# A change to a kernel

A Trainium2 kernel in raw Bass. Each change is traced through the code before it is run; then its result is given, and at the end why.

## The inputs

The reference program's inputs, by name, type and shape:

~~~text
x: float32 [32, 64, 128]
ctx_1024: float32 [32, 64, 128]
fside_BxSx3_0: float32 [32, 64, 3]
L0_attn_gain: float32 []
L0_attn_w_q: float32 [128, 128]
L0_attn_w_k: float32 [128, 128]
L0_attn_w_v: float32 [128, 128]
L0_attn_w_o: float32 [128, 128]
L0_xattn_Wq: float32 [128, 128]
L0_xattn_bq: float32 [128]
L0_xattn_Wk: float32 [128, 128]
L0_xattn_bk: float32 [128]
L0_xattn_Wv: float32 [128, 128]
L0_xattn_bv: float32 [128]
L0_xattn_Wo: float32 [128, 128]
L0_xattn_bo: float32 [128]
L0_ffn_w_gate: int32 [384, 128]
L0_ffn_w_up: int32 [384, 128]
L0_ffn_w_down: int32 [128, 384]
L1_attn_w_q: float32 [128, 128]
L1_attn_s_q: float32 []
L1_attn_b_q: float32 [128]
L1_attn_w_k: float32 [128, 128]
L1_attn_s_k: float32 []
L1_attn_b_k: float32 [128]
L1_attn_w_v: float32 [128, 128]
L1_attn_s_v: float32 []
L1_attn_b_v: float32 [128]
L1_attn_w_o: float32 [128, 128]
L1_attn_s_o: float32 []
L1_attn_b_o: float32 [128]
L1_xattn_Wq: float32 [128, 128]
L1_xattn_bq: float32 [128]
L1_xattn_Wk: float32 [128, 128]
L1_xattn_bk: float32 [128]
L1_xattn_Wv: float32 [128, 128]
L1_xattn_bv: float32 [128]
L1_xattn_Wo: float32 [128, 128]
L1_xattn_bo: float32 [128]
L1_xattn_P: float32 [16, 16]
L1_ffn_w_gate: float32 [384, 128]
L1_ffn_w_up: float32 [384, 128]
L1_ffn_w_down: float32 [128, 384]
L2_attn_w_attn: float32 [128, 384]
L2_attn_w_proj: float32 [128, 128]
L2_xattn_ln_m_g: float32 [128]
L2_xattn_ln_m_b: float32 [128]
L2_xattn_ln_l_g: float32 [128]
L2_xattn_ln_l_b: float32 [128]
L2_xattn_Wq: float32 [128, 1024]
L2_xattn_Wkv: float32 [128, 2048]
L2_xattn_Wout: float32 [1024, 128]
L2_ffn_base_w: float32 [128, 128]
L2_ffn_base_b: float32 [128]
L2_ffn_lora_A: float32 [8, 128, 16]
L2_ffn_lora_B: float32 [8, 16, 128]
L2_ffn_router_w: float32 [8, 128]
L2_ffn_router_b: float32 [8]
L3_attn_Wq: float32 [128, 128]
L3_attn_Wk: float32 [128, 128]
L3_attn_Wv: float32 [128, 128]
L3_attn_conv_q: float32 [128, 4]
L3_attn_conv_k: float32 [128, 4]
L3_attn_conv_v: float32 [128, 4]
L3_attn_Wb: float32 [128, 4]
L3_attn_fir_s: float32 [128, 3]
L3_attn_fir_m: float32 [128, 15]
L3_attn_fir_l: float32 [128, 64]
L3_attn_gW1: float32 [2688, 256]
L3_attn_gb1: float32 [256]
L3_attn_gW2: float32 [256, 20]
L3_attn_gb2: float32 [20]
L3_attn_log_tau: float32 [4]
L3_attn_eps_logit: float32 [4, 5]
L3_attn_norm_w: float32 [32]
L3_attn_Wo: float32 [128, 128]
L3_xattn_Wq: float32 [128, 128]
L3_xattn_bq: float32 [128]
L3_xattn_Wk: float32 [128, 128]
L3_xattn_bk: float32 [128]
L3_xattn_Wv: float32 [128, 128]
L3_xattn_bv: float32 [128]
L3_xattn_Wo: float32 [128, 128]
L3_xattn_bo: float32 [128]
L3_ffn_router_w: float32 [128, 8]
L3_ffn_w1: float32 [8, 128, 128]
L3_ffn_w2: float32 [8, 128, 128]
L3_ffn_shared_gate_up: float32 [128, 256]
L3_ffn_shared_down: float32 [128, 128]
L3_ffn_shared_gate_w: float32 [128, 1]
~~~

## The kernel

This version passes the check below. Parts that the changes do not touch are left out, as marked.

~~~python
from contextlib import ExitStack
import numpy as np
import concourse.bass as bass
from concourse import mybir
ALU = mybir.AluOpType
ACT = mybir.ActivationFunctionType
AX = mybir.AxisListType.X
F32 = mybir.dt.float32
I32 = mybir.dt.int32
P = 128
SEQ = 64
B = 32
NTOK = B * SEQ
NT = NTOK // P
NS = 2
TS = 2
ST = TS * P
SQ = ST // SEQ
NITER = NT // (NS * TS)
H, HD = 16, 8
GR = 4
H2, D2 = 16, 64
KV2 = 2 * SEQ
# ... lines 24 to 27 left out
PERIODS = np.geomspace(0.01, 1.0, 4).astype(np.float32)
INV_FREQ = (2.0 * np.pi / PERIODS).astype(np.float32)
PI_A, PI_B = 6.28125, 0.0019340515136718750
PI_C = float(2 * np.pi - PI_A - PI_B)
def constants():
    i = np.arange(P)[:, None]
    j = np.arange(P)[None, :]
    c = {}
    c["ident"] = (i == j)
    h, f = np.arange(2 * 32)[None, :] // 32, np.arange(2 * 32)[None, :] % 32
    c["key_sums"] = (i // 64 == f // 16) & ((f // HD) % 2 == h)
    c["causal"] = (i % SEQ <= j % SEQ)
    c["within"] = (i % SEQ <= np.arange(SEQ)[None, :])
    i64, j64 = i % 64, np.arange(64)[None, :]
# ... lines 42 to 45 left out
    c["halves"] = ((i // 32) % 2 == np.arange(2)[None, :])
    c["ident32"] = (i % 32 == np.arange(32)[None, :])
    c["head_bias"] = np.where(i // HD == j // HD, 0.0, -1e30)
    c["parity"] = ((i // HD) % 2 == np.arange(2)[None, :])
    c["pair"] = ((i // (2 * HD)) % 2 == np.arange(2)[None, :])
    c["headsel"] = (i // 32 == np.arange(4)[None, :])
    d = np.arange(P) % HD
    rows = np.arange(8)[:, None]
    c["sin_sel"] = np.pad(np.where(rows == d % 4, np.where(d < 4, -1.0, 1.0), 0.0), ((0, P - 8), (0, 0)))
    c["cos_sel"] = np.pad((rows - 4 == d % 4) * 1.0, ((0, P - 8), (0, 0)))
    k = np.arange(156)[None, :]
# ... lines 57 to 62 stand in the diff
    c["half_pi"] = np.full((P, 1), np.pi / 2)
    c["one_row"] = np.ones((P, P))
    return {n: np.ascontiguousarray(a, dtype=np.float32) for n, a in c.items()}
def offsets(widths):
    at, n = {}, 0
    for name, w in widths:
        at[name] = (n, w)
        n += w
    return at, n
CONST_W = [(n, a.shape[1]) for n, a in constants().items()]
A_W = [("L0a_gain", 1)] + [(f"L0x_{n}", w) for n, w in (("Wq", P), ("Wk", P), ("Wv", P), ("Wo", P), ("bq", 1),
# ... lines 74 to 76 left out
      [(f"L1x_{n}", w) for n, w in (("Wq", P), ("Wk", P), ("Wv", P), ("Wo", P), ("bq", 1), ("bk", 1), ("bv", 1),
       ("bo", P), ("P", H))]
# ... lines 79 to 97 left out
    def up(self, name=None):
        self.n += 1
        if name:
            assert name not in self.made, name
            self.made[name] = self.n
        return self.sem, 1
    def at(self, name):
        return self.sem, self.known[self.label, name] if self.known else 1
    def now(self):
        return self.sem, self.n
# ... lines 108 to 113 left out
def bc(ap, axis, n):
    u = ap.unsqueeze(axis)
    shape = list(u.shape)
    shape[axis] = n
    return u.to_broadcast(shape)
# ... lines 119 to 127 left out
def decoder(nc, x, ctx_in, coords, const_d, aw_d, raw_d, intw_d, cw_d, stat_d, fd_d, out, known):
    es = ExitStack()
    with es:
        def sb(name, shape, dt=F32):
            return es.enter_context(nc.sbuf_tensor(name, shape, dt))
        def sem(name):
            return es.enter_context(nc.semaphore(name))
        X = sb("X", [P, NT, P])
        CT = sb("CT", [P, NTOK])
        CN = sb("CN", [P, NTOK])
        ROT = sb("ROT", [P, 2, NTOK])
        XT = ROT[:, 0, :]
        CC = sb("CC", [P, NCONST])
        PA = sb("PA", [P, NFD])
# ... lines 142 to 145 left out
        WC = sb("WC", [P, NCW])
        G1S = sb("G1S", [P, 256])
        AR = sb("AR", [P, NS, ARENA])
        MASKS = sb("MASKS", [P, 24])
        SM = sb("SM", [P, 64])
        PR5 = sb("PR5", [P, 44])
        PS = [es.enter_context(nc.psum_tensor(f"PS{s}", [P, 4, 512], F32)) for s in range(NS)]
        T, A, V, G, S = nc.tensor, nc.scalar, nc.vector, nc.gpsimd, nc.sync
        engine_names = ("pe", "act", "dve", "pool")
        main = Stream([sem(f"{e}_main") for e in engine_names], "main", known)
        streams = [Stream([sem(f"{e}_stream{s}") for e in engine_names], s, known)
                   for s in range(NS)]
        pair = Stream([sem(f"{e}_pair") for e in engine_names], "pair", known)
        SC = sb("SC", [P, NS, 640])
        for s, st in enumerate(streams):
            st.s, st.ps, st.ar = s, PS[s], AR[:, s, :]
            st.x = sb(f"x{s}", [P, TS, P])
            st.xn = sb(f"xn{s}", [P, TS, P])
            st.xb = sb(f"xb{s}", [P, TS, P])
            st.xt = sb(f"xt{s}", [P, ST])
            st.ct = sb(f"ct{s}", [P, ST])
# ... lines 167 to 173 stand in the diff
        small = {}
        o = NAW + 22 * P
        for name, w in (("bn6", 6 * NT), ("mv2", 2 * NT), ("rstd", NT), ("s9", 36), ("r9", 36), ("th", 4 * NT),
                        ("nn", 4 * NT), ("sc8", 8 * NT)):
            small[name] = PA[:, o:o + w]
            o += w
        assert o <= NFD
        bn6, mv2, th, nn, sc8 = (small[n].rearrange("p (t k) -> p t k", t=NT) for n in ("bn6", "mv2", "th", "nn", "sc8"))
        rstd, s9, r9 = (small[n] for n in ("rstd", "s9", "r9"))
        AM = sb("AM", [P, 16])
        SCB = sb("SCB", [P, 16])
        top = sb("top", [1, 1])
        def cc(name):
            o, w = CONST[name]
            return CC[:, o:o + w]
# ... lines 189 to 194 left out
        ident = cc("ident")
# ... lines 196 to 233 left out
        def vector_prologue():
# ... lines 235 to 243 left out
            V.tensor_reduce(s9[:, :], w9, AX, ALU.max, apply_absolute_value=True).then_inc(*v.up())
            V.wait_ge(*v.now())
            V.tensor_scalar(s9[:, :], s9[:, :], float(1 / 7.0), 1e-12, ALU.mult, ALU.max).then_inc(*v.up())
            V.wait_ge(*a.at("l0a.squares"))
            V.tensor_reduce(SM[:, 0:4], sq4, AX, ALU.add).then_inc(*v.up("l0a.sums"))
# ... lines 249 to 253 left out
            V.tensor_scalar(q9, q9, RND, RND, ALU.add, ALU.subtract).then_inc(*v.up())
# ... lines 255 to 269 left out
            for t in range(NT):
                V.tensor_scalar(cnt[:, t, :], ctok[:, t, :], mv2[:, t, 0:1], rstd[:, t:t + 1], ALU.subtract,
# ... lines 272 to 274 left out
            V.tensor_scalar(L0F[:, :, :], iw, float(np.float32(1.0 / 127.0)), None, ALU.mult).then_inc(*v.up())
            V.wait_ge(fs_there, 16)
            for n in range(4):
                V.tensor_scalar(th[:, :, n], fs[:, :, n % 3], float(INV_FREQ[n]), None, ALU.mult).then_inc(*v.up())
            V.wait_ge(*v.now())
            V.tensor_scalar(L0F[:, 6:9, :], L0F[:, 6:9, :], 0.5, None, ALU.mult).then_inc(*v.up())
            V.tensor_scalar(nn[:, :, :], th[:, :, :], float(1 / (2 * np.pi)), RND, ALU.mult, ALU.add).then_inc(*v.up())
            V.wait_ge(*v.now())
            V.tensor_scalar(nn[:, :, :], nn[:, :, :], RND, None, ALU.subtract).then_inc(*v.up())
# ... lines 284 to 292 left out
        def vector_masks(o, w, name, scaled):
            v = main.dve
            for k, (bias, scale, mask) in enumerate((("bq", "sq", "parity"), ("bk", "sk", "pair"))):
                for h in range(2):
                    c, mk = o + 4 * k + 2 * h, cc(mask)[:, h:h + 1]
                    if scaled:
                        V.tensor_tensor(MASKS[:, c:c + 1], mk, w(f"{name}_{scale}"), ALU.mult).then_inc(*v.up())
                    else:
                        V.tensor_copy(MASKS[:, c:c + 1], mk).then_inc(*v.up())
                    V.tensor_tensor(MASKS[:, c + 1:c + 2], mk, w(f"{name}_{bias}"), ALU.mult).then_inc(*v.up())
        def pool_prologue():
            v, g = main.dve, main.pool
            for st in streams:
                G.memset(st.vo[:, :, :, :, :], 0.0).then_inc(*g.up())
                for c in range(2):
# ... lines 308 to 313 stand in the diff
            G.wait_ge(*g.now())
            G.tensor_tensor(rstd[:, :], rstd[:, :], bc(cc("half_neg")[:, 0], 1, NT), ALU.pow).then_inc(*g.up("ctx.rstd"))
            G.wait_ge(*v.at("l0a.sums"))
            G.tensor_scalar(SM[:, 4:8], SM[:, 0:4], 1.0 / P, None, ALU.mult).then_inc(*g.up())
            G.wait_ge(*g.now())
            G.tensor_tensor(SM[:, 8:12], SM[:, 4:8], bc(cc("half_pos")[:, 0], 1, 4), ALU.pow).then_inc(*g.up("l0a.norms"))
        def tensor_prologue():
            p, a, v = main.pe, main.act, main.dve
            T.wait_ge(ctx_there, 16)
            T.wait_ge(cc_there, 16)
            for k in range(4):
                if k >= 2:
                    T.wait_ge(*a.at(f"ctx.columns{k - 2}"))
                for j in range(4):
                    m = T.transpose(PS[k % 2][:, 0, j * P:(j + 1) * P], ctok[:, 4 * k + j, :], ident)
# ... lines 329 to 331 left out
            for w in range(9):
                m = T.transpose(PS[1][:, 1 + w // 4, (w % 4) * P:(w % 4 + 1) * P], q9t[:, w, :], ident)
            m.then_inc(*p.up("l1f.weights_t"))
            T.wait_ge(*v.at("l0a.weights"))
            for w in range(4):
                m = T.transpose(PS[0][:, 1, w * P:(w + 1) * P], sq4[:, w, :], ident)
            m.then_inc(*p.up("l0a.weights_t"))
            T.wait_ge(*v.at("ctx.normed"))
            for k in range(4, 8):
                T.wait_ge(*a.at(f"ctx.columns{k - 2}"))
                for j in range(4):
                    m = T.transpose(PS[k % 2][:, 0, j * P:(j + 1) * P], cnt[:, 4 * (k - 4) + j, :], ident)
                m.then_inc(*p.up(f"ctx.columns{k}"))
            T.wait_ge(stat_there, 16)
            for n in range(20):
                m = T.matmul(PS[0][0:80, 2, 0:256], lhsT=cc("statsel")[:, 76 - 4 * n:156 - 4 * n],
                             rhs=stat[:, 256 * n:256 * n + 256], start=(n == 0), stop=(n == 19))
            m.then_inc(*p.up("gate.sums"))
        def scalar_prologue():
# ... lines 351 to 353 left out
            for k in range(4):
                A.wait_ge(*p.at(f"ctx.columns{k}"))
                A.copy(CT[:, 4 * k * P:4 * (k + 1) * P], PS[k % 2][:, 0, :]).then_inc(*a.up(f"ctx.columns{k}"))
# ... lines 357 to 362 left out
            A.copy(L0A[:, :, :], PS[0][:, 1, :].rearrange("p (w d) -> p w d", d=P)).then_inc(*a.up())
            for k in range(4, 8):
                A.wait_ge(*p.at(f"ctx.columns{k}"))
                A.copy(CN[:, 4 * (k - 4) * P:4 * (k - 3) * P], PS[k % 2][:, 0, :]).then_inc(*a.up(f"ctx.columns{k}"))
# ... lines 367 to 371 left out
            A.activation(sc8[:, :, 4:8], nn[:, :, :], ACT.Sin, scale=-1.0, bias=cc("half_pi")).then_inc(*a.up())
            A.wait_ge(*p.at("gate.sums"))
            A.copy(G1S[0:80, :], PS[0][0:80, 2, 0:256]).then_inc(*a.up())
# ... lines 375 to 379 left out
        def vector_norm(st, k):
# ... lines 381 to 389 left out
            for j in range(TS):
                V.tensor_scalar(st.xn[:, j, :], st.x[:, j, :], st.mv[:, j, 0:1], st.sc[:, 2 + j:3 + j], ALU.subtract,
                                ALU.mult).then_inc(*v.up(f"{k}.xn{j}"))
            yield
        def pool_norm(st, k, factor=1.0, eps=1e-5):
            g = st.pool
            G.wait_ge(*st.dve.at(f"{k}.var1"))
            G.tensor_scalar(st.sc[:, 0:TS], st.mv[:, :, 1], factor, eps, ALU.mult, ALU.add).then_inc(*g.up())
            G.wait_ge(*g.now())
            G.tensor_tensor(st.sc[:, 2:2 + TS], st.sc[:, 0:TS], cc("half_neg")[:, 0:TS], ALU.pow).then_inc(
# ... lines 400 to 402 left out
        def keep_clock(st, bank, first, second):
            for _ in range(second if st.s else first):
                T.matmul(st.ps[:, bank, 0:ST], lhsT=ident, rhs=CC[:, 0:ST], start=True, stop=True)
        def tensor_norm(st, k, early=()):
# ... lines 407 to 412 left out
            for j in range(TS):
                m = T.transpose(st.ps[:, 0, j * P:(j + 1) * P], st.xn[:, j, :], ident)
            m.then_inc(*st.pe.up(f"{k}.xt"))
            yield
        def scalar_norm(st, k, early=()):
# ... lines 418 to 421 left out
            A.copy(st.xt[:, :], st.ps[:, 0, 0:ST]).then_inc(*st.act.up(f"{k}.xt"))
            yield
        def tensor_values(st, k, src, weight, bank):
            w4_ = weight.rearrange("p (r g n) -> p r g n", r=GR, g=2)
            for q in range(SQ):
                for g in range(2):
                    m = T.matmul(st.ps[64 * g:64 * g + 64, bank, q * SEQ:(q + 1) * SEQ],
                                 lhsT=src[:, q * SEQ:(q + 1) * SEQ], rhs=w4_[:, :, g, :], start=True, stop=True)
            m.then_inc(*st.pe.up(f"{k}.values"))
        def scalar_values(st, k, bank):
            A.wait_ge(*st.pe.at(f"{k}.values"))
            for g in range(2):
                rows = slice(64 * g, 64 * g + 64)
# ... lines 435 to 479 stand in the diff
            out_ = st.ps[:, 0, 0:TS * H * (HD + 1)].rearrange("p (j r c h k) -> p j r c h k", j=TS, r=GR, c=2, h=2)
            vo = st.vo[:, :, :, :, :].rearrange("p (q r) c h k -> p q r c h k", q=SQ)
            for h in range(2):
                for q in range(SQ):
                    o = (r * SQ + q) * P + SEQ * h
                    rows = slice(64 * (q % 2), 64 * (q % 2) + 64)
                    m = T.matmul(out_[rows, q // 2, r, :, h, :], lhsT=AT[:, o:o + SEQ], rhs=vo[:, q, r, :, h, :],
# ... lines 487 to 500 stand in the diff
            if eps:
                V.tensor_scalar(rec, sums, eps, None, ALU.add).then_inc(*v.up())
                V.wait_ge(*v.now())
                V.reciprocal(rec, rec).then_inc(*v.up())
            else:
                V.reciprocal(rec, sums).then_inc(*v.up())
            V.wait_ge(*v.now())
            V.tensor_tensor(st.on[:, :, :].rearrange("p j (h d) -> p (j h) d", d=HD), weighed(st)[:, :, 0:HD],
                            bc(rec, 2, HD), ALU.mult).then_inc(*v.up(f"{k}.weighed"))
        def tensor_features(st, k):
            T.wait_ge(*st.dve.at(f"{k}.weighed"))
            for j in range(TS):
                m = T.transpose(st.ps[:, 1, j * P:(j + 1) * P], st.on[:, j, :], ident)
            m.then_inc(*st.pe.up(f"{k}.features"))
        def tensor_project(st, k, weight):
            for j in range(TS):
                m = T.matmul(st.ps[:, 3, j * P:(j + 1) * P], lhsT=st.ot[:, j * P:(j + 1) * P], rhs=weight,
                             start=True, stop=True)
            m.then_inc(*st.pe.up(f"{k}.out"))
        def vector_project(st, k, scale_o, res):
            V.wait_ge(*st.pe.at(f"{k}.out"))
            V.scalar_tensor_tensor(st.x[:, :, :], st.ps[:, 3, 0:ST].rearrange("p (j d) -> p j d", d=P), scale_o, res,
# ... lines 523 to 529 stand in the diff
                m.then_inc(*st.pe.up(f"{k}.keys"))
                tensor_values(st, k, src, w(f"{k}_Wv"), 1)
            own = src is st.xt
            yield from tensor_norm(st, k, early=() if own else (keys,))
            T.wait_ge(*st.act.at(f"{k}.xt"))
            if own:
                keys()
            for n, wn in enumerate(("Wq", "Wqp") if rope else ("Wq",)):
                m = T.matmul(ps[:, 0, n * ST:(n + 1) * ST], lhsT=w(f"{k}_{wn}"), rhs=st.xt[:, :], start=True, stop=True)
            m.then_inc(*st.pe.up(f"{k}.qk"))
# ... lines 540 to 557 stand in the diff
                km = ar[:, 2 * ST:4 * ST].rearrange("p (q h t) -> p q h t", q=SQ, h=2)
                T.wait_ge(*st.act.at(f"{k}.operands" if rope else f"{k}.values1"))
                T.wait_ge(*st.dve.at(f"{k}.operands"))
                for q in range(SQ):
                    for r in range(GR):
                        rows = slice(32 * r, 32 * r + 32)
                        m = T.matmul(ps[:, r, q * P:(q + 1) * P], lhsT=qm[rows, q, :, :], rhs=km[rows, q, :, :],
                                     start=True, stop=True)
# ... lines 566 to 586 stand in the diff
                        A.activation(km[:, :, h, :], ps[:, 2, 0:ST].rearrange("p (q t) -> p q t", q=SQ), ACT.Identity,
                                     scale=MASKS[:, o:o + 1], bias=MASKS[:, o + 1:o + 2]).then_inc(*a.up())
                scalar_values(st, k, 1)
            yield from scalar_norm(st, k, early=() if own else (keys,))
# ... lines 591 to 597 stand in the diff
                    if g % 8 >= 5:
                        A.activation(qp[:, :, g, :], qf.rearrange("p (q t) -> p q t", q=SQ), ACT.Copy,
                                     scale=mix[:, g:g + 1]).then_inc(*a.up(f"{k}.qp{g}"))
            elif rope:
                rq = ar[:, 4 * ST:8 * ST].rearrange("p (c n t) -> p c n t", c=2, n=2)
                qm = ar[:, 0:2 * ST].rearrange("p (q h t) -> p q h t", q=SQ, h=2)
                A.wait_ge(*st.dve.at(f"{k}.rotated"))
                for n, (dst, mask) in enumerate(((qm, "parity"), (km, "pair"))):
# ... lines 606 to 612 stand in the diff
            A.activation(st.ot[:, :], ps[:, 1, 0:ST], ACT.Identity, scale=scale_v, bias=w(f"{k}_bv")).then_inc(
                *a.up(f"{k}.biased"))
            yield
# ... lines 616 to 626 stand in the diff
                for g in range(H):
                    if g % 8 < 5:
                        V.tensor_scalar(qp[:, :, g, :], qf.rearrange("p (q t) -> p q t", q=SQ), mix[:, g:g + 1], None,
                                        ALU.mult).then_inc(*v.up(f"{k}.qp{g}"))
            else:
                qm = ar[:, 0:2 * ST].rearrange("p (q h t) -> p q h t", q=SQ, h=2)
                km = ar[:, 2 * ST:4 * ST].rearrange("p (q h t) -> p q h t", q=SQ, h=2)
                if rope is not None:
                    rq = ar[:, 4 * ST:8 * ST].rearrange("p (c n t) -> p c n t", c=2, n=2)
                    for c, biases in enumerate((("bq", "bk"), ("bqp", "bkp"))):
                        for n, bias in enumerate(biases):
                            V.scalar_tensor_tensor(rq[:, c, n, :], ps[:, 2 * n, c * ST:(c + 1) * ST], w(f"{k}_{bias}"),
# ... lines 639 to 641 left out
                        *v.up(f"{k}.rotated"))
                    V.wait_ge(*v.now())
                    for n, (dst, mask) in enumerate(((qm, "parity"), (km, "pair"))):
                        V.tensor_scalar(dst[:, :, 0, :], rq[:, 0, n, :].rearrange("p (q t) -> p q t", q=SQ),
                                        cc(mask)[:, 0:1], None, ALU.mult).then_inc(*v.up(f"{k}.operands" if n else None))
                else:
                    for h in range(2):
                        o = masks + 2 * h
                        V.tensor_scalar(qm[:, :, h, :], ps[:, 0, 0:ST].rearrange("p (q t) -> p q t", q=SQ),
# ... lines 651 to 657 stand in the diff
            yield
            V.wait_ge(*st.pool.at(f"{k}.xb"))
            vector_project(st, k, scale_o, st.xb[:, :, :])
            yield
        def pool_attention(st, k, w):
            yield from pool_norm(st, k)
            G.wait_ge(*st.dve.at(f"{k}.xn1"))
            G.tensor_tensor(st.xb[:, :, :], st.x[:, :, :], bc(w(f"{k}_bo"), 1, TS), ALU.add).then_inc(
                *st.pool.up(f"{k}.xb"))
            for _ in range(5):
                yield
        def tensor_l0_attention(st):
            k, ps, ar = "L0a", st.ps, st.ar
            w = L0A[:, :, :].rearrange("p w d -> p (w d)")
            qf = ar[:, 0:512].rearrange("p (j n) -> p j n", j=TS)
# ... lines 673 to 684 left out
            for q in range(SQ):
                rows = slice(SEQ * (q % 2), SEQ * (q % 2) + SEQ)
                m = T.matmul(ps[:, q % 2, (q // 2) * P:(q // 2 + 1) * P], lhsT=qf[rows, q // 2, 0:P],
                             rhs=qf[rows, q // 2, P:2 * P], start=True, stop=True)
            m.then_inc(*st.pe.up(f"{k}.scores"))
# ... lines 690 to 704 left out
        def scalar_l0_attention(st):
# ... lines 706 to 712 left out
            A.copy(ar[:, 1024:1024 + ST], ps[:, 2, 0:ST]).then_inc(*a.up())
            yield
            yield
            A.wait_ge(*st.dve.at(f"{k}.below"))
            A.activation(g4, g4, ACT.Exp, scale=0.125).then_inc(*a.up(f"{k}.exps"))
            yield
            A.wait_ge(*st.pe.at(f"{k}.mixed"))
            A.copy(ar[:, 2048:2560], ps[:, 3, :]).then_inc(*a.up(f"{k}.mixed"))
# ... lines 721 to 735 left out
        def vector_l0_attention(st):
# ... lines 737 to 742 left out
            mx = st.sc[:, 128:132].rearrange("p (a b) -> p a b", a=2)
# ... lines 744 to 746 left out
            V.tensor_reduce(ss, sq, AX, ALU.add).then_inc(*v.up())
# ... lines 748 to 751 left out
            V.tensor_scalar(ss, ss, float(1 / np.sqrt(HD)), 1e-4, ALU.mult, ALU.add).then_inc(*v.up())
# ... lines 753 to 755 left out
            V.tensor_tensor(qk, pq, bc(ss, 3, HD), ALU.mult).then_inc(*v.up(f"{k}.qk"))
            yield
            V.wait_ge(*st.pe.at(f"{k}.scores"))
            V.tensor_tensor(g4, ps[:, 0:2, 0:2 * P].rearrange("p a (b n) -> p a b n", b=2),
                            bc(bc(cc("head_bias"), 1, 2), 1, 2), ALU.add).then_inc(*v.up())
            V.wait_ge(*v.now())
            V.tensor_reduce(mx, g4, AX, ALU.max).then_inc(*v.up())
            V.wait_ge(*v.now())
            V.tensor_tensor(g4, g4, bc(mx, 3, P), ALU.subtract).then_inc(*v.up(f"{k}.below"))
            yield
            V.wait_ge(*st.act.at(f"{k}.exps"))
            V.tensor_reduce(mx, g4, AX, ALU.add).then_inc(*v.up())
            V.wait_ge(*v.now())
            V.reciprocal(mx, mx).then_inc(*v.up())
            V.wait_ge(*v.now())
            V.tensor_tensor(g4, g4, bc(mx, 3, P), ALU.mult).then_inc(*v.up(f"{k}.shares"))
# ... lines 772 to 800 left out
        def scalar_l0_ffn(st):
# ... lines 802 to 805 left out
            A.activation(st.ar[:, 0:3 * ST], gate, ACT.Tanh, scale=0.5).then_inc(*st.act.up(f"{k}.tanh"))
# ... lines 807 to 836 left out
        def scalar_part_a(st, i):
            cols = bass.ds(i * (NS * ST) + st.s * ST, ST)
            A.copy(st.ct[:, :], CT[:, cols]).then_inc(*st.act.up())
# ... lines 840 to 847 left out
            A.copy(XT[:, cols], st.xt[:, :]).then_inc(*st.act.up("L1f.kept"))
            yield
        def vector_part_a(st, i):
# ... lines 851 to 862 left out
            V.wait_ge(*st.act.at("L1f.kept"))
            V.tensor_reduce(st.sc[:, 4:5], st.xt[:, :], AX, ALU.max, apply_absolute_value=True).then_inc(*v.up())
# ... lines 865 to 901 left out
        def scalar_cross_weights(name, first):
# ... lines 903 to 905 left out
            for b in range(2):
                for g in range(2):
                    A.copy(heads[:, b, g, :, :], bank[3 + 2 * g + b].rearrange("p (c d) -> p c d", d=P)).then_inc(
                        *main.act.up(f"{name}.kept" if b and g else None))
        def tensor_scale(name, col, after=None):
            p, v = main.pe, main.dve
            if after:
                T.wait_ge(*v.at(f"{after}.scale"))
            T.wait_ge(*v.at(f"{name}.most"))
            T.transpose(bank[7][0:1, 0:P], col, ident).then_inc(*p.up(f"{name}.row"))
            T.wait_ge(*v.at(f"{name}.top"))
            T.matmul(bank[7][:, P:P + 1], lhsT=cc("one_row")[0:1, :], rhs=top[:, :], start=True, stop=True).then_inc(
                *p.up(f"{name}.top"))
        def vector_scale(name, dst, factor=None):
            p, v = main.pe, main.dve
            V.wait_ge(*p.at(f"{name}.row"))
            V.tensor_reduce(top[:, :], bank[7][0:1, 0:P], AX, ALU.max).then_inc(*v.up(f"{name}.top"))
# ... lines 923 to 932 left out
            V.reciprocal(SCB[:, dst + 1:dst + 2], SCB[:, dst:dst + 1]).then_inc(*v.up(f"{name}.scale"))
        def tensor_l1_ffn():
# ... lines 935 to 945 left out
            tensor_scale("up", AM[:, 9:10])
            tensor_scale("gate", AM[:, 10:11], after="up")
            for n in range(4):
# ... lines 949 to 955 left out
                for c, sel in enumerate(("cos_sel", "sin_sel")):
                    T.matmul(bank[2 + 2 * (n % 2) + c], lhsT=cc(sel)[0:8, :], rhs=rot8, start=True, stop=True).then_inc(
# ... lines 958 to 962 left out
            T.wait_ge(*a.at("cross.scores.kept"))
            tensor_cross_weights("cross.out", 2, 3)
            tensor_scale("product", AM[:, 9:10])
            T.wait_ge(*a.at("cross.out.kept"))
# ... lines 967 to 974 left out
        def scalar_l1_ffn():
            p, a, v = main.pe, main.act, main.dve
            for c in range(NC):
                for n in range(6):
                    e = 6 * c + n
                    A.wait_ge(*p.at(f"hidden{e}"))
                    A.copy((U if n < 3 else Gt)[:, n % 3, c * CH:(c + 1) * CH], bank[e % 8]).then_inc(*a.up(f"hidden{e}"))
            A.wait_ge(*v.at("gate.scale"))
            for c in range(2):
                A.activation(chunk(U, c), chunk(U, c), ACT.Identity, scale=SCB[:, 3:4], bias=cc("round")).then_inc(
                    *a.up(f"up{c}"))
            for c in range(NC):
# ... lines 987 to 989 left out
                A.activation(TH[c % 2], chunk(Gt, c), ACT.Tanh, scale=0.5).then_inc(*a.up(f"tanh{c}"))
                if c + 2 < NC:
                    A.activation(chunk(U, c + 2), chunk(U, c + 2), ACT.Identity, scale=SCB[:, 3:4],
                                 bias=cc("round")).then_inc(*a.up(f"up{c + 2}"))
                A.wait_ge(*p.at(f"angles{c}"))
                A.copy(XQ[c % 2][0:8, :], bank[c % 2][0:8, :]).then_inc(*a.up(f"angles{c}"))
                for n in range(2):
                    A.wait_ge(*p.at(f"rotation{c}{n}"))
                    A.copy(ROT[:, n, 512 * c:512 * c + 512], bank[2 + 2 * (c % 2) + n]).then_inc(*a.up(f"rotation{c}{n}"))
            scalar_cross_weights("cross.scores", 0)
            A.wait_ge(*v.at("gated.scale"))
            for c in range(NC):
                A.activation(chunk(Gt, c), chunk(Gt, c), ACT.Identity, scale=SCB[:, 7:8], bias=cc("round")).then_inc(
# ... lines 1003 to 1005 left out
            for c in range(NC):
                A.activation(chunk(Gt, c), chunk(Gt, c), ACT.Identity, scale=SCB[:, 10:11], bias=cc("round")).then_inc(
# ... lines 1008 to 1010 left out
        def vector_l1_ffn():
            p, a, v = main.pe, main.act, main.dve
            V.tensor_tensor(AM[:, 0:1], SM[:, 0:1], SM[:, 1:2], ALU.max).then_inc(*v.up("x.most"))
            vector_scale("x", 0)
            for c in range(NC + 1):
                if c < NC:
# ... lines 1017 to 1022 left out
                    V.tensor_scalar(xq, xq, RND, SCB[:, 0:1], ALU.subtract, ALU.mult).then_inc(*v.up(f"x.rounded{c}"))
# ... lines 1024 to 1029 left out
            V.tensor_reduce(AM[:, 9:11], AM[:, 1:9].rearrange("p (a b) -> p a b", a=2), AX, ALU.max).then_inc(
# ... lines 1031 to 1034 left out
            for c in range(NC):
# ... lines 1036 to 1039 left out
                V.tensor_scalar(g, g, RND, SCB[:, 4:5], ALU.subtract, ALU.mult).then_inc(*v.up(f"gate{c}"))
                V.wait_ge(*a.at(f"up{c}"))
                V.tensor_scalar(chunk(U, c), chunk(U, c), RND, None, ALU.subtract).then_inc(*v.up())
# ... lines 1043 to 1045 left out
                V.tensor_scalar(th_, th_, RND, 65535.0, ALU.subtract, ALU.min).then_inc(*v.up())
# ... lines 1047 to 1051 left out
            V.tensor_reduce(AM[:, 9:10], AM[:, 1:5], AX, ALU.max).then_inc(*v.up("gated.most"))
            vector_scale("gated", 6)
            V.tensor_tensor(SCB[:, 12:13], SCB[:, 6:7], SCB[:, 2:3], ALU.mult).then_inc(*v.up())
            for c in range(NC):
                u, g = chunk(U, c), chunk(Gt, c)
                V.wait_ge(*a.at(f"gated{c}"))
                V.scalar_tensor_tensor(g, g, RND, u, ALU.subtract, ALU.mult).then_inc(*v.up())
# ... lines 1059 to 1061 left out
            V.tensor_reduce(AM[:, 9:10], AM[:, 1:5], AX, ALU.max).then_inc(*v.up("product.most"))
# ... lines 1063 to 1068 left out
            for c in range(NC):
                g, xs = chunk(Gt, c), X[:, 4 * c:4 * c + 4, :]
                V.wait_ge(*a.at(f"product{c}"))
                V.tensor_scalar(g, g, RND, None, ALU.subtract).then_inc(*v.up(f"product{c}"))
# ... lines 1073 to 1077 left out
        def scalar_prepare_c():
            a = main.act
            A.wait_ge(wc_there, 16)
            A.activation(PR5[:, 4:24], wc("L3a_eps"), ACT.Tanh, scale=0.5).then_inc(*a.up("paths.tanh"))
            A.activation(SM[:, 0:4], wc("L3a_tau"), ACT.Abs).then_inc(*a.up())
            A.wait_ge(*a.now())
            A.activation(SM[:, 0:4], SM[:, 0:4], ACT.Exp, scale=-1.0).then_inc(*a.up())
            A.wait_ge(*a.now())
            A.activation(SM[:, 0:4], SM[:, 0:4], ACT.Ln, bias=1.0).then_inc(*a.up("paths.log"))
        def vector_prepare_c():
# ... lines 1088 to 1093 left out
            V.tensor_reduce(PR5[:, 28:32], PR5[:, 4:24].rearrange("p (h c) -> p h c", c=5), AX, ALU.add).then_inc(*v.up())
# ... lines 1095 to 1104 left out
        def pool_prepare_c():
            G.wait_ge(wc_there, 16)
            for n in range(3):
                w4c = wc("L3a_cw")[:, 4 * n * P:4 * (n + 1) * P].rearrange("p (k c) -> p k c", k=4)
                G.tensor_tensor(w4c, w4c, bc(wc("L3a_w")[:, n * P:(n + 1) * P], 1, 4), ALU.mult).then_inc(*main.pool.up())
# ... lines 1110 to 1117 left out
        def tensor_l2_attention(st):
# ... lines 1119 to 1131 left out
            for q in range(SQ):
                for r in range(GR):
# ... lines 1134 to 1136 left out
                    if q == SQ - 1:
                        m.then_inc(*st.pe.up(f"{k}.scores{r}"))
            yield
            T.wait_ge(*st.act.at(f"{k}.values1"))
            T.wait_ge(*st.dve.at(f"{k}.masked0"))
            for r in range(GR):
                T.wait_ge(*st.dve.at(f"{k}.masked{r}"))
# ... lines 1144 to 1150 left out
        def scalar_l2_attention(st):
# ... lines 1152 to 1157 left out
            A.activation(lo, lo, ACT.Exp).then_inc(*a.up(f"{k}.exps"))
            A.wait_ge(*st.dve.at(f"{k}.features"))
            for h in range(2):
                A.activation(dst[:, 1, :, h, :], f[:, ST:2 * ST].rearrange("p (q t) -> p q t", q=SQ), ACT.Copy,
                             scale=cc("pair")[:, h:h + 1]).then_inc(*a.up(f"{k}.keys" if h else None))
# ... lines 1163 to 1165 left out
            A.copy(st.ot[:, :], st.ps[:, 1, 0:ST]).then_inc(*a.up(f"{k}.features"))
            yield
            yield
        def vector_l2_attention(st):
# ... lines 1170 to 1172 left out
            AT = ar[:, 6144:8192]
# ... lines 1174 to 1176 left out
            V.wait_ge(*st.act.at(f"{k}.exps"))
            V.scalar_tensor_tensor(f, ps[:, 0, :], 0.0, lo, ALU.max, ALU.add).then_inc(*v.up(f"{k}.features"))
            V.wait_ge(*v.now())
            for h in range(2):
                V.tensor_scalar(dst[:, 0, :, h, :], f[:, 0:ST].rearrange("p (q t) -> p q t", q=SQ),
                                cc("parity")[:, h:h + 1], None, ALU.mult).then_inc(*v.up(f"{k}.queries" if h else None))
            yield
            for r in range(GR):
                V.wait_ge(*st.pe.at(f"{k}.scores{r}"))
                V.tensor_tensor(AT[:, 512 * r:512 * r + 512].rearrange("p (n k) -> p n k", k=P),
                                ps[:, r, :].rearrange("p (q k) -> p q k", k=P), bc(cc("causal"), 1, SQ),
                                ALU.mult).then_inc(*v.up(f"{k}.masked{r}"))
# ... lines 1189 to 1216 left out
        def tensor_cross():
            G2, O2 = (cross_w[:, m:m + 2, :, :].rearrange("p m c d -> p (m c) d") for m in (0, 2))
            for n in range(len(JOBS) + LAG["out"]):
# ... lines 1220 to 1228 left out
                for st, j in at_lag(n, LAG["scores"]):
# ... lines 1230 to 1236 left out
                    m.then_inc(*st.pe.up(f"{d.name}.scores"))
# ... lines 1238 to 1242 left out
                for st, j in at_lag(n, LAG["weigh"]):
                    d = Cross(st, j)
                    T.wait_ge(*st.dve.at("L2x.tokens"))
                    T.wait_ge(*st.act.at(f"{d.name}.turned"))
# ... lines 1247 to 1250 left out
                for st, j in at_lag(n, LAG["turn"]):
# ... lines 1252 to 1255 left out
                    m.then_inc(*st.pe.up(f"{d.name}.turned"))
# ... lines 1257 to 1266 left out
        def scalar_cross():
            for n in range(len(JOBS) + LAG["weigh"]):
# ... lines 1269 to 1273 left out
                for st, j in at_lag(n, LAG["weigh"]):
                    d = Cross(st, j)
                    A.wait_ge(*st.pe.at(f"{d.name}.weighed"))
                    A.copy(d.weighed, d.sums.rearrange("p q g t -> p g q t")).then_inc(*st.act.up(f"{d.name}.weighed"))
                for st, j in at_lag(n, LAG["turn"]):
                    d = Cross(st, j)
                    A.wait_ge(*st.pe.at(f"{d.name}.turned"))
                    A.copy(d.buf, d.bank).then_inc(*st.act.up(f"{d.name}.turned"))
                for st, j in at_lag(n, LAG["scores"] + 1):
                    d = Cross(st, j)
                    A.wait_ge(*st.dve.at(f"{d.name}.below"))
                    A.activation(d.buf, d.buf, ACT.Exp, scale=D2 ** -0.5).then_inc(*st.act.up(f"{d.name}.exps"))
        def vector_cross():
            for n in range(len(JOBS) + LAG["out"]):
                for st, j in at_lag(n, LAG["scores"]):
                    d, v = Cross(st, j), st.dve
                    V.wait_ge(*st.pe.at(f"{d.name}.scores"))
                    scores = d.bank.rearrange("p (n k) -> p n k", k=P)
                    V.tensor_reduce(d.most, scores, AX, ALU.max).then_inc(*v.up())
                    V.wait_ge(*v.now())
                    V.tensor_tensor(d.blocks, scores, bc(d.most, 2, P), ALU.subtract).then_inc(*v.up(f"{d.name}.below"))
# ... lines 1295 to 1298 left out
                for st, j in at_lag(n, LAG["scores"] + 1):
                    d, v = Cross(st, j), st.dve
                    V.wait_ge(*st.act.at(f"{d.name}.exps"))
                    V.tensor_reduce(d.total, d.blocks, AX, ALU.add).then_inc(*v.up())
# ... lines 1303 to 1317 left out
        def scalar_l2_cross(st):
            yield
            A.wait_ge(*st.pe.at("L2x.xt"))
            A.activation(st.kvt[:, :, SEQ:KV2], st.ps[:, 0, 0:ST].rearrange("p (q t) -> p q t", q=SQ), ACT.Identity,
                         scale=wc("L2x_lg"), bias=wc("L2x_lb")).then_inc(*st.act.up("L2x.latents"))
# ... lines 1323 to 1334 left out
        def vector_ranks(v, lg, gt, cnt, ties=None):
# ... lines 1336 to 1341 left out
                V.tensor_tensor(ties, ties, bc(cc("before").rearrange("p (e j) -> p e j", e=NE), 1, TS),
                                ALU.mult).then_inc(*v.up())
# ... lines 1344 to 1346 left out
            V.tensor_reduce(cnt, gt, AX, ALU.add).then_inc(*v.up())
# ... lines 1348 to 1372 left out
        def scalar_l2_ffn(st):
# ... lines 1374 to 1376 left out
            A.wait_ge(*st.dve.at(f"{k}.below"))
            A.activation(lg, lg, ACT.Exp).then_inc(*st.act.up(f"{k}.exps"))
            yield
            A.wait_ge(*st.pe.at(f"{k}.shares_t"))
            A.copy(st.ar[:, ST:2 * ST], st.ps[:, 0, 0:ST]).then_inc(*st.act.up(f"{k}.shares_t"))
            yield
            yield
        def vector_l2_ffn(st):
# ... lines 1385 to 1389 left out
            mx = sc[:, 4:6]
# ... lines 1391 to 1395 left out
            V.tensor_reduce(mx, lg, AX, ALU.max).then_inc(*v.up())
            V.wait_ge(*v.now())
            V.tensor_tensor(lg, lg, bc(mx, 2, NE), ALU.subtract).then_inc(*v.up(f"{k}.below"))
# ... lines 1399 to 1401 left out
            V.wait_ge(*st.act.at(f"{k}.exps"))
            V.tensor_tensor(lg, lg, cnt, ALU.mult).then_inc(*v.up())
            V.wait_ge(*v.now())
            V.tensor_reduce(mx, lg, AX, ALU.add).then_inc(*v.up())
            V.wait_ge(*v.now())
            V.reciprocal(mx, mx).then_inc(*v.up())
            V.wait_ge(*v.now())
            V.tensor_scalar(mx, mx, 2.0, None, ALU.mult).then_inc(*v.up())
            V.wait_ge(*v.now())
            V.tensor_tensor(lg, lg, bc(mx, 2, NE), ALU.mult).then_inc(*v.up())
# ... lines 1412 to 1422 left out
        def pool_l2_ffn(st):
            k = "L2f"
            yield from pool_norm(st, k)
            G.wait_ge(*st.dve.at(f"{k}.xn1"))
            G.tensor_tensor(st.xb[:, :, :], st.x[:, :, :], bc(wc("L2f_bb"), 1, TS), ALU.add).then_inc(
# ... lines 1428 to 1470 left out
        def tensor_l3_attention(st):
# ... lines 1472 to 1609 left out
            for j in range(TS):
                T.wait_ge(*v.at(f"{k}.parts{j}"))
# ... lines 1612 to 1629 left out
        def scalar_l3_attention(st):
# ... lines 1631 to 1634 left out
            A.copy(d.xtp[:, :, 3:SEQ + 3], ps[:, 0, 0:ST].rearrange("p (q t) -> p q t", q=SQ)).then_inc(*a.up(f"{k}.xt"))
            A.wait_ge(*a.now())
            A.copy(st.xt[:, :].rearrange("p (q t) -> p q t", q=SQ), d.xtp[:, :, 3:SEQ + 3]).then_inc(
# ... lines 1638 to 1640 left out
            A.activation(d.th[:, 0:512], ps[:, 0, :], ACT.Tanh, scale=0.5).then_inc(*a.up(f"{k}.tanh_qk"))
# ... lines 1642 to 1644 left out
            A.activation(d.beta.rearrange("p h j -> p j h"), ps[:, 2, 0:8].rearrange("p (j h) -> p j h", h=4), ACT.Tanh,
                         scale=0.5).then_inc(*a.up(f"{k}.beta"))
# ... lines 1647 to 1654 left out
            A.activation(d.paths[:, :, 3, :], ps[:, 3, 0:ST].rearrange("p (j n) -> p j n", j=TS), ACT.Copy,
                         scale=0.5).then_inc(*a.up(f"{k}.path_v"))
# ... lines 1657 to 1694 left out
            for c in range(2):
                A.activation(d.hg[:, c * ST:(c + 1) * ST], ps[:, 1 + c, 0:ST], ACT.Gelu,
                             bias=wc("L3a_gb1")[:, c:c + 1]).then_inc(*a.up(f"{k}.gelu" if c else None))
# ... lines 1698 to 1710 left out
        def vector_l3_attention(st):
# ... lines 1712 to 1735 left out
            def both_shares():
                lh = SC[:, :, 64:104].rearrange("p s (n c) -> p s n c", c=5)
                mx = SC[:, :, 104:112]
# ... lines 1739 to 1750 left out
            def both_rms():
                for u in streams:
                    V.wait_ge(*u.dve.at(f"{k}.mixed_squares"))
                mx = SC[:, :, 104:112]
# ... lines 1755 to 1853 left out
            mx = sc[:, 104:112].rearrange("p (j h) -> p j h", j=TS)
# ... lines 1855 to 1943 left out
        def vector_l3_ffn(st):
# ... lines 1945 to 1951 left out
            mx, sg = sc[:, 4:6], sc[:, 40:42]
# ... lines 1953 to 2049 left out
def kernel(**inputs):
# ... lines 2051 to 2060 left out
    def pack(table, widths):
        parts = [table[n] for n, _ in widths]
        for p_, (n, w) in zip(parts, widths):
            assert p_.shape == (P, w), (n, p_.shape, w)
        return np.ascontiguousarray(np.concatenate(parts, axis=1))
# ... lines 2066 to 2127 left out
~~~

## The check

Each version is built for the chip and then run in the instruction-level simulator with its race detector on. The run must end, and the outputs must be finite and agree with the reference within bounds. A version can fail by a data race, a semaphore race, a deadlock, NaN or inf, wrong values, a read of memory that it has not written, or a refusal by the build. The simulator fills memory that was never written with NaN and refuses most reads of bytes that still belong to an earlier tile. The race detector takes semaphore waits and drains, with what follows from them, as order. Queue order serves between TensorE's matmuls and transposes, except in the row-tile case below; on another engine it does not order a compute instruction's write after an earlier compute instruction's read, whatever the distance. It also counts as data races, when nothing orders them, two engines on one PSUM bank and 32-partition quadrant, reads included; two matmuls from different row tiles of one tiling mode into one bank and quadrant; and two Pool instructions in which different Q7 cores both read or both write the same 16 partitions, the cores being counted from each operand's start partition. A wait on an engine's compute instruction covers its earlier compute instructions. Most reads of SBUF or PSUM bytes last written under another tensor's name are refused, padding included.

## Change 1, to the kernel above

~~~diff
--- before.py
+++ after.py
@@ -57,6 +57,8 @@
     c["statsel"] = np.where(k - 76 == i // 32, np.where(i // 32 < 3, 1.0 / 32, 1.0), 0.0)
     e = np.arange(NE)
     c["before"] = np.broadcast_to((e[None, :] < e[:, None]).reshape(1, NE * NE), (P, NE * NE))
+    block = np.arange(4 * P)[None, :] // 64
+    c["lesser"] = -1.0 * ((i % 32 < 8) & (i % 32 == block))
     c["half_neg"] = np.full((P, 8), -0.5)
     c["half_pos"] = np.full((P, 1), 0.5)
     c["round"] = np.full((P, 1), RND)
@@ -167,7 +169,7 @@
             st.kvt = sb(f"kvt{s}", [P, SQ, KV2])
             st.ot = sb(f"ot{s}", [P, ST])
             st.vo = sb(f"vo{s}", [P, SQ * GR, 2, 2, HD + 1])
-            st.on = sb(f"on{s}", [P, TS, P])
+            st.on = st.xn
             st.bn = sb(f"bn{s}", [P, TS, 6])
             st.mv = sb(f"mv{s}", [P, TS, 2])
             st.sc = SC[:, s, :]
@@ -308,6 +310,7 @@
                     G.wait_ge(*g.now())
                     G.memset(st.vo[64 * c:64 * c + 64, :, c, :, HD], 1.0).then_inc(*g.up())
                 G.wait_ge(*g.now())
+            G.memset(SC[:, :, 480:608], 0.0).then_inc(*g.up())
             G.wait_ge(cc_there, 16)
             G.wait_ge(*v.at("ctx.var"))
             G.tensor_scalar(rstd[:, :], mv2[:, :, 1], 1e-5, None, ALU.add).then_inc(*g.up())
@@ -435,45 +438,70 @@
                 A.copy(st.vo[rows, :, g, :, 0:HD],
                        st.ps[rows, bank, 0:SQ * SEQ].rearrange("p (n h d) -> p n h d", h=2, d=HD)).then_inc(
                     *st.act.up(f"{k}.values{g}"))
-        def vector_softmax(st, k, width, E):
-            v = st.dve
+        def most(st, r):
+            return st.sc[:, 480 + 32 * r:480 + 32 * r + 8]
+        def attention_parts(st):
+            return st.ar[:, 4096:4096 + P], st.ar[:, 6144:8192]
+        def vector_softmax(st, k):
             for r in range(GR):
-                n = 512 // width
-                sc3 = st.ps[:, r, :].rearrange("p (a k) -> p a k", k=width)
-                er = E[:, 512 * r:512 * r + 512]
-                mx = st.sc[:, 64 + 8 * r:64 + 8 * r + n]
                 V.wait_ge(*st.pe.at(f"{k}.scores{r}"))
-                V.tensor_reduce(mx, sc3, AX, ALU.max).then_inc(*v.up())
-                V.wait_ge(*v.now())
-                V.tensor_tensor(er.rearrange("p (a k) -> p a k", k=width), sc3, bc(mx, 2, width),
-                                ALU.subtract).then_inc(*v.up(f"{k}.below{r}"))
-        def scalar_softmax(st, k, parts, scale):
-            def kept(u, r):
+                V.tensor_reduce(most(st, r), st.ps[:, r, :].rearrange("p (a k) -> p a k", k=SEQ), AX, ALU.max).then_inc(
+                    *st.dve.up(f"{k}.most{r}"))
+        def scalar_softmax(st, k, scale):
+            def kept(u):
+                A.wait_ge(*u.pe.at(f"{k}.most_t"))
+                A.copy(attention_parts(u)[0], u.ps[:, 3, 0:P]).then_inc(*u.act.up(f"{k}.most_t"))
+            def exps(u, r):
                 A.wait_ge(*u.pe.at(f"{k}.turned{r}"))
-                A.copy(parts(u)[1][:, 512 * r:512 * r + 512], u.ps[:, r, :]).then_inc(*u.act.up(f"{k}.turned{r}"))
-            E = parts(st)[0]
-            for r in range(GR):
-                er = E[:, 512 * r:512 * r + 512]
-                A.wait_ge(*st.dve.at(f"{k}.below{r}"))
-                A.activation(er, er, ACT.Exp, scale=scale).then_inc(*st.act.up(f"{k}.exps{r}"))
-                if r:
-                    kept(st, r - 1)
-                elif st.s:
-                    kept(streams[0], GR - 1)
+                A.activation(attention_parts(u)[1][:, 512 * r:512 * r + 512], u.ps[:, r, :], ACT.Exp,
+                             scale=scale).then_inc(*u.act.up(f"{k}.exps{r}"))
+            kept(st)
             if st.s:
-                kept(st, GR - 1)
-        def tensor_softmax(st, k, parts, weigh, lag):
-            E = parts(st)[0]
-            for r in range(GR):
-                T.wait_ge(*st.act.at(f"{k}.exps{r}"))
-                for n in range(4):
-                    m = T.transpose(st.ps[:, r, n * P:(n + 1) * P], E[:, (4 * r + n) * P:(4 * r + n + 1) * P], ident)
-                m.then_inc(*st.pe.up(f"{k}.turned{r}"))
-                if st.s or r >= lag:
-                    weigh(st if r >= lag else streams[0], (r - lag) % GR)
+                exps(streams[0], 2)
+                exps(streams[0], 3)
+            exps(st, 0)
+            exps(st, 1)
             if st.s:
-                for r in range(GR - lag, GR):
-                    weigh(st, r)
+                exps(st, 2)
+                exps(st, 3)
+        def tensor_softmax(st, k, turned_scores):
+            def scores(u):
+                for r in range(3):
+                    T.wait_ge(*u.dve.at(f"{k}.most{r}"))
+                for n in range(SQ):
+                    for r in range(3):
+                        turned_scores(u, r, n)
+                T.wait_ge(*u.dve.at(f"{k}.most3"))
+                T.matmul(u.ps[:, 3, 0:P], lhsT=u.sc[:, 480:608], rhs=ident, start=True, stop=True).then_inc(
+                    *u.pe.up(f"{k}.most_t"))
+            def less(u, r, n):
+                rows = slice(32 * r, 32 * r + 32)
+                m = T.matmul(u.ps[:, r, n * P:(n + 1) * P], lhsT=cc("lesser")[rows, n * P:(n + 1) * P],
+                             rhs=attention_parts(u)[0][rows, :], start=False, stop=(n == SQ - 1))
+                if n == SQ - 1:
+                    m.then_inc(*u.pe.up(f"{k}.turned{r}"))
+            def less_most(u):
+                T.wait_ge(*u.act.at(f"{k}.most_t"))
+                for n in range(SQ):
+                    turned_scores(u, 3, n)
+                    for r in range(3):
+                        less(u, r, n)
+                for n in range(SQ):
+                    less(u, 3, n)
+            def weigh(u, *quarters):
+                for r in quarters:
+                    T.wait_ge(*u.act.at(f"{k}.values1"))
+                    T.wait_ge(*u.act.at(f"{k}.exps{r}"))
+                    tensor_weigh(u, k, attention_parts(u)[1], r)
+            scores(st)
+            if st.s:
+                weigh(streams[0], 0)
+            less_most(st)
+            if st.s:
+                weigh(streams[0], 1, 2, 3)
+                weigh(st, 0, 1)
+                tensor_features(streams[0], k)
+                weigh(st, 2, 3)
         def weighed(st):
             return st.ps[:, 0, 0:TS * H * (HD + 1)].rearrange("p (n k) -> p n k", k=HD + 1)
         def tensor_weigh(st, k, AT, r):
@@ -487,14 +515,6 @@
                                  start=True, stop=True)
             if r == GR - 1:
                 m.then_inc(*st.pe.up(f"{k}.weighed"))
-        def attention_parts(st):
-            return st.ar[:, 4096:6144], st.ar[:, 6144:8192]
-        def tensor_attention_weigh(k):
-            def weigh(st, r):
-                T.wait_ge(*st.act.at(f"{k}.values1"))
-                T.wait_ge(*st.act.at(f"{k}.turned{r}"))
-                tensor_weigh(st, k, attention_parts(st)[1], r)
-            return weigh
         def vector_weigh(st, k, eps):
             v, rec, sums = st.dve, st.sc[:, 96:96 + TS * H], weighed(st)[:, :, HD]
             V.wait_ge(*st.pe.at(f"{k}.weighed"))
@@ -523,7 +543,20 @@
                                    ALU.mult, ALU.add).then_inc(*st.dve.up(f"{k}.x"))
         def tensor_attention(st, k, w, src, mix=False, rope=False):
             ps, ar = st.ps, st.ar
-            E, AT = ar[:, 4096:6144], ar[:, 6144:8192]
+            def masked(u):
+                return (u.ar[:, o:o + 2 * ST].rearrange("p (q h t) -> p q h t", q=SQ, h=2) for o in (0, 2 * ST))
+            def turned_scores(u, r, q):
+                rows = slice(32 * r, 32 * r + 32)
+                qm, km = masked(u)
+                T.matmul(u.ps[:, r, q * P:(q + 1) * P], lhsT=km[rows, q, :, :], rhs=qm[rows, q, :, :],
+                         start=(q == 0), stop=False)
+            def turned_mixed(u, r, q):
+                qp = u.ar[:, 0:16 * ST].rearrange("p (q g t) -> p q g t", q=SQ, g=H)
+                kf = u.ar[:, 6144 + ST + q * SEQ:6144 + ST + (q + 1) * SEQ]
+                for g in range(2):
+                    h = 4 * r + 2 * g
+                    T.matmul(u.ps[64 * g:64 * g + 64, r, q * P:(q + 1) * P], lhsT=kf, rhs=qp[:, q, h:h + 2, :],
+                             start=(q == 0), stop=False)
             def keys():
                 for n, wn in enumerate(("Wk", "Wkp") if rope else ("Wk",)):
                     m = T.matmul(ps[:, 2, n * ST:(n + 1) * ST], lhsT=w(f"{k}_{wn}"), rhs=src[:, :], start=True, stop=True)
@@ -540,18 +573,17 @@
             yield
             if mix:
                 qp = ar[:, 0:16 * ST].rearrange("p (q g t) -> p q g t", q=SQ, g=H)
-                kf = AT[:, ST:2 * ST]
+                kf = ar[:, 4352:4352 + ST]
                 T.wait_ge(*st.act.at(f"{k}.values1"))
                 for r in range(GR):
                     T.wait_ge(*st.dve.at(f"{k}.qp{(3, 4, 11, 12)[r]}"))
                     if r in (1, 3):
                         T.wait_ge(*st.act.at(f"{k}.qp{(0, 7, 0, 15)[r]}"))
                     for q in range(SQ):
-                        for g in (2 * r, 2 * r + 1):
-                            o = q * P + (g % 2) * SEQ
-                            for h in range(2):
-                                m = T.matmul(ps[64 * h:64 * h + 64, r, o:o + SEQ], lhsT=qp[:, q, 2 * g + h, :],
-                                             rhs=kf[:, q * SEQ:(q + 1) * SEQ], start=True, stop=True)
+                        for g in range(2):
+                            o, h = q * P + g * SEQ, 4 * r + 2 * g
+                            m = T.matmul(ps[:, r, o:o + SEQ], lhsT=qp[:, q, h:h + 2, :],
+                                         rhs=kf[:, q * SEQ:(q + 1) * SEQ], start=True, stop=True)
                     m.then_inc(*st.pe.up(f"{k}.scores{r}"))
             else:
                 qm = ar[:, 0:2 * ST].rearrange("p (q h t) -> p q h t", q=SQ, h=2)
@@ -566,21 +598,24 @@
                         if q == SQ - 1:
                             m.then_inc(*st.pe.up(f"{k}.scores{r}"))
             yield
-            tensor_softmax(st, k, attention_parts, tensor_attention_weigh(k), 1)
-            yield
-            tensor_features(st, k)
-            yield
-            T.wait_ge(*st.act.at(f"{k}.biased"))
-            tensor_project(st, k, w(f"{k}_Wo"))
+            tensor_softmax(st, k, turned_mixed if mix else turned_scores)
+            yield
+            if st.s:
+                T.wait_ge(*streams[0].act.at(f"{k}.biased"))
+                tensor_project(streams[0], k, w(f"{k}_Wo"))
+                tensor_features(st, k)
+            yield
+            if st.s:
+                T.wait_ge(*st.act.at(f"{k}.biased"))
+                tensor_project(st, k, w(f"{k}_Wo"))
             yield
         def scalar_attention(st, k, w, masks=None, mix=None, rope=False, scale_v=1.0, own=False):
             ps, ar, a = st.ps, st.ar, st.act
-            E, AT = ar[:, 4096:6144], ar[:, 6144:8192]
             km = ar[:, 2 * ST:4 * ST].rearrange("p (q h t) -> p q h t", q=SQ, h=2)
             def keys():
                 A.wait_ge(*st.pe.at(f"{k}.keys"))
                 if mix is not None:
-                    A.activation(AT[:, ST:2 * ST], ps[:, 2, 0:ST], ACT.Identity, bias=w(f"{k}_bk")).then_inc(*a.up())
+                    A.activation(ar[:, 4352:4352 + ST], ps[:, 2, 0:ST], ACT.Identity, bias=w(f"{k}_bk")).then_inc(*a.up())
                 elif not rope:
                     for h in range(2):
                         o = masks + 4 + 2 * h
@@ -591,7 +626,7 @@
             if own:
                 keys()
             if mix is not None:
-                qf = AT[:, 0:ST]
+                qf = ar[:, 4608:4608 + ST]
                 qp = ar[:, 0:16 * ST].rearrange("p (q g t) -> p q g t", q=SQ, g=H)
                 A.wait_ge(*st.dve.at(f"{k}.qf"))
                 for g in range(H):
@@ -606,7 +641,7 @@
                     A.activation(dst[:, :, 1, :], rq[:, 0, n, :].rearrange("p (q t) -> p q t", q=SQ), ACT.Copy,
                                  scale=cc(mask)[:, 1:2]).then_inc(*a.up(f"{k}.operands" if n else None))
             yield
-            scalar_softmax(st, k, attention_parts, float(1 / np.sqrt(np.float32(HD))))
+            scalar_softmax(st, k, float(1 / np.sqrt(np.float32(HD))))
             yield
             yield
             A.wait_ge(*st.pe.at(f"{k}.features"))
@@ -616,11 +651,10 @@
             yield
         def vector_attention(st, k, w, masks=None, mix=None, rope=None, scale_o=1.0):
             ps, ar, v = st.ps, st.ar, st.dve
-            E, AT = ar[:, 4096:6144], ar[:, 6144:8192]
             yield from vector_norm(st, k)
             V.wait_ge(*st.pe.at(f"{k}.qk"))
             if mix is not None:
-                qf = AT[:, 0:ST]
+                qf = ar[:, 4608:4608 + ST]
                 qp = ar[:, 0:16 * ST].rearrange("p (q g t) -> p q g t", q=SQ, g=H)
                 V.tensor_scalar(qf, ps[:, 0, 0:ST], w(f"{k}_bq"), None, ALU.add).then_inc(*v.up(f"{k}.qf"))
                 V.wait_ge(*v.now())
@@ -651,7 +685,7 @@
                                         MASKS[:, o:o + 1], MASKS[:, o + 1:o + 2], ALU.mult, ALU.add).then_inc(
                             *v.up(f"{k}.operands" if h else None))
             yield
-            vector_softmax(st, k, SEQ, E)
+            vector_softmax(st, k)
             yield
             vector_weigh(st, k, None)
             yield
~~~

### Trace

1. Hunks in order.
- `lesser`: new [128, 512] constant, 2 KiB per partition in `CC`.
- `st.on = st.xn`: the attention output takes the normed tile's buffer, saving 1 KiB per stream.
- Pool memset of `SC[:, :, 480:608]`.
- Softmax helpers: maxima go to `sc[480+32r : +8]`. `kept` copies bank 3 to `ar[4096:4224]`, `exps` writes `ar[6144:8192]`, and PE recomputes turned scores and adds minus the maximum.
- `attention_parts` and `tensor_attention_weigh` moved or removed.
- `tensor_attention`: new `masked`, `turned_scores`, `turned_mixed`; mix keys at `ar[4352:4608]`; mix scores made with M=128.
- PE tail: features and projection of stream 0 move into stream 1's turns.
- `scalar_attention`: mix keys to 4352, `qf` read at 4608. `vector_attention`: `qf` at 4608.

2. Space. `lesser` adds 512*4 = 2048 bytes and the two removed `on` tiles free 2*256*4 = 2048 bytes. Net growth is zero.

3. `on` as `xn`. Could the weighed write hit a pending read of `xn`? PE transposes `xn` before `{k}.xt`. The DVE write of `on` follows its wait on `{k}.weighed`, a later PE instruction, and a PE wait covers the earlier transposes. The next `xn` write follows `vector_project`, which waits on `{k}.out`, after the features transposes. Closed for the printed layers.

4. Maxima matmul. `lhsT=u.sc[:, 480:608]` reads 128 columns, of which DVE writes 480-487, 512-519, 544-551 and 576-583. Is the rest NaN? The Pool memset writes both streams' range once. `pool_norm` comes later on Pool and its result is awaited before attention proceeds, so memset before maxima follows from that. The result at partition 32r+b, column p, is the maximum of block b for score row p. Other users of these columns in left-out lines cannot be checked.

5. Subtraction. For r=0, n=0, `lesser[0:32, 0:128]` has -1 at row 0 for columns 0-63 and at row 1 for 64-127. The output gets minus maximum of blocks 0 and 1. For r=3, n=3, rows 96-127 and columns 384-511 pick rows 102 and 103, blocks 6 and 7. The original score block for q holds key halves 2q and 2q+1, so the indices agree.

6. Accumulation bits. In `turned_scores`, q=0 has start=True and clears bank r on all four quadrants. q=1..3 write disjoint columns with clear bits and overwrite, and `less` then adds, as the Trainium skill's PSUM page states. In `turned_mixed`, g=0 writes partitions 0-63 and g=1 writes 64-127. Each start at q=0 clears only its own quadrants. Sound. Masked scores and `less` use the same row tile 32r in bank r. The mixed form uses K=128 before `less` with K=32, another tiling mode.

7. Bank 3. Scores r=3 are reduced by DVE (`most3`), then PE writes `most_t` into `ps[:, 3, 0:P]`, ACT copies it, and PE waits on `act {k}.most_t` before the turned write with start. Banks 0-2 are rewritten only after waits on `most0..2`. No unordered pair is seen.

8. Waits across streams. PE for stream 0: scores, then less_most, which needs ACT `kept(st0)`. ACT then does exps(0,0), exps(0,1). PE for stream 1: scores; weigh(0,0) needs exps(0,0); less_most needs `kept(st1)`, first in ACT's stream 1 turn. ACT then does exps(0,2), (0,3), whose turned increments exist already, and then exps of stream 1. weigh(0,1,2,3) proceeds, and `tensor_features(streams[0])` needs DVE's weigh of stream 0, whose input is `weighed` of stream 0. No cycle. Weigh r=0 overwrites bank 0 after exps0 has read it; the later quarters are written to bank 0 too, so banks 1-3 remain intact for their exps.

9. The mix layer, writers. ACT in `keys()` now writes `ar[:, 4352:4352 + ST]`, i.e. 4352-4607. DVE writes `qf` at 4608-4863, and ACT reads it there. `qp` occupies 0-4095. `kept` writes 4096-4223. These are disjoint.

10. The mix layer, first scores. `kf = ar[:, 4352:4352 + ST]` reads the new key address. Heads: r=0, g=0 gives h=0,1; g=1 gives 2,3. Formerly g=0 and 1 gave heads 2g+h, the same, with partition half h. M=128 over (head, t) agrees.

11. The mix layer, second scores. Does `turned_mixed` read the same keys? It has `kf = u.ar[:, 6144 + ST + q * SEQ:6144 + ST + (q + 1) * SEQ]`. For q=0 this is 6400-6463, q=1 is 6464-6527, q=3 is 6592-6655. The old place was `AT[:, ST:2*ST]` = 6400-6655, and the hunks moved its writer to 4352. No line printed now writes keys at 6400-6655; in the mix layer the printed writer in that range is `exps(u, 0)`, which writes 6144-6655. The keys do not come from there.

12. What do those bytes hold at the read? In the mix layer ACT's `exps(u, 0)` waits on `turned0`, issued by PE after all `turned_mixed(u, 0..2, n)` and also after the r=3, n=3 call, since n=3's `turned_scores(u, 3, 3)` precedes `less(u, 0, 3)`. So this layer's exps arrive after every read, in order: no race. The reads find a previous layer's data in the same `AR` tensor. The packed weights name `L1x_P` with width H for the mix, and `L0x` weights stand before it; an ordinary attention of that kind leaves exponentials at 6144-8191. The exact order of layers is in left-out lines, but with such a layer first the bytes are written and finite.

13. Consequence. AT for L1x becomes exp(scale * (q·stale - max(q·k))), not the attention scores. The denominator comes from the same wrong exponentials, so the weights are positive and normalized but unrelated to the real keys. Stale exponentials of ordinary size times mixed queries, scaled by 0.354, hardly overflow. The output is finite and wrong in every block.

14. Forecast. The certain fault is the stale `kf` offset in `turned_mixed`, on every schedule. It should show as finite wrong outputs. A never-written read would need the mix layer to be the arena's first user of those columns, and inf would need an exponent overflow; both are less likely. Waits and banks of the rest close in steps 6 to 8.

Verdict before the run: it gives wrong values (chance of passing: 4 in 100).

### Result

The version produced NaN or inf.

~~~text
NonfiniteError: dt.float32@PS0_set:[[2048, 128], [1, 512]]_acted has 191 nonfinite elements, 0.29144287109375%
~~~

## Trying a fix

Step 11 found this fault. The message's 191 elements are 0.29144287109375% of a 128 by 512 activation result over one PS0 bank: likely `exps` of stream 0 in the mix layer, overflowing where step 13 thought that unlikely. `turned_mixed` must read `kf` from 4352.

~~~diff
--- before.py
+++ after.py
@@ -553,5 +553,5 @@
             def turned_mixed(u, r, q):
                 qp = u.ar[:, 0:16 * ST].rearrange("p (q g t) -> p q g t", q=SQ, g=H)
-                kf = u.ar[:, 6144 + ST + q * SEQ:6144 + ST + (q + 1) * SEQ]
+                kf = u.ar[:, 4352 + q * SEQ:4352 + (q + 1) * SEQ]
                 for g in range(2):
                     h = 4 * r + 2 * g
~~~

Both score passes now read the keys that `keys()` writes at 4352 to 4607, so each turned score less its maximum stays near or below zero and the exponentials stay finite. `kept` ends at 4223 and `qf` starts at 4608, so no new overlap or space arises. The remaining risk is a left-out user of those columns, of `SC` columns 480 to 607 or of `st.on`, or rounding at the bounds. Chance of passing: 87 in 100.

The patched version passed the check.

The pass confirms that moving `kf` to 4352 clears the non-finite values; the patched version was not run on a chip. It does not show which instruction overflowed: the cause rests on left-out layer order for that and says "likely". The patch cures the fault, adds no wait and gives up no overlap or part of the change. No other printed line still reads the mixed keys at the old place.

## Why change 1 failed

The rule comes from the arithmetic in the code: an exponent is sure to stay near or below zero when the subtracted maximum was taken from the same scores. Before the change the mixed keys were multiplied once. `vector_softmax` reduced `sc3` and subtracted the maximum from that same `sc3`, and PE only transposed the exponentials afterwards, so no second read of the keys could differ. A chip would be harmed too: the failing code makes it read the same wrong address and form wrong weights, whether or not a value overflows.

The trace in hindsight. Steps 11 and 12 found the stale `kf`. Step 13 then went wrong: "Stale exponentials of ordinary size times mixed queries, scaled by 0.354, hardly overflow", and step 14 ranked wrong values first on that basis. Neither the size of the stale data nor that of the queries was established. Step 12 took an ordinary attention's exponentials as the likely content, though the layer order and some of the arena's writers are not printed.

The printed code did show that the guard was gone. `most` is reduced from scores made with the real keys, while `exps` applies `ACT.Exp` to other products over 128 rows. Nothing bounds that difference, and at a scale of 1/sqrt(8) a single value above about 251 reaches inf in fp32. Step 13's "positive and normalized" also fails once an exponential is inf. Exact magnitudes could not be derived from the print, but non-finite values deserved more weight than step 14 gave them. The patched version passed with the key address alone changed.

To carry over. When a softmax recomputes its scores in a second product and subtracts a maximum taken from the first, check that both products read the same operand values after a buffer moves. If they may differ, the subtraction no longer bounds the exponent, so weigh inf as well as wrong values.
